# A change to a kernel

A Trainium2 kernel in Tile for eight cores. Each change is traced through the code before it is run; then its result is given, and at the end why.

## The inputs

From the reference program:

~~~python
kernel_name = 'mk_recurrent_d1_jaxref_r8_4fe92c'
~~~

The reference program's inputs, by name, type and shape, before any split over the cores:

~~~text
L0_attn_x: bfloat16 [8, 512, 128]
L0_attn_uv_w: bfloat16 [128, 256]
L0_attn_o_w: bfloat16 [128, 128]
L0_attn_rpe_pos_w: bfloat16 [1, 32]
L0_attn_rpe_ln_w: bfloat16 [3, 32]
L0_attn_rpe_ln_b: bfloat16 [3, 32]
L0_attn_rpe_fc_w: bfloat16 [3, 32, 32]
L0_attn_rpe_out_ln_w: bfloat16 [32]
L0_attn_rpe_out_ln_b: bfloat16 [32]
L0_attn_rpe_out_w: bfloat16 [32, 128]
L0_ffn_W1: bfloat16 [8, 128, 512]
L0_ffn_b1: bfloat16 [8, 512]
L0_ffn_W2: bfloat16 [8, 512, 128]
L0_ffn_b2: bfloat16 [8, 128]
L0_ffn_Wr: bfloat16 [128, 8]
L0_ffn_br: bfloat16 [8]
L0_ffn_gamma: bfloat16 [128]
L0_ffn_beta: bfloat16 [128]
~~~

## The kernel

This version passes the check below. Lines that stand in the diff are not repeated here, as marked.

~~~python
import ml_dtypes
import numpy as np
import concourse.bass as bass
from concourse import mybir
from concourse.libnrt import PhysicalAddress
from concourse.replica_groups import get_dma_mask_from_physical, logical_to_physical_core_id
F32 = mybir.dt.float32
BF = mybir.dt.bfloat16
U32 = mybir.dt.uint32
AF = mybir.ActivationFunctionType
# ... lines 11 to 18 stand in the diff
def _tables():
    idx = (4 * np.arange(128)[None, :] + np.arange(4)[:, None]).reshape(-1)
    k = idx.astype(np.float64) + 0.5
    def cs(rows):
        ang = 2 * np.pi * np.outer(rows, k) / 1024.0
        t = np.stack([np.cos(ang), np.sin(ang)], 1)
        t = t.reshape(4, 128, 2, 512).transpose(1, 0, 2, 3)
# ... lines 26 to 300 stand in the diff
                base = arm.logical - arm.logical % 8
                rank = arm.logical % 8
                phys = [logical_to_physical_core_id(base + r, arm.node_id_4, trn_type="TRN2") for r in range(8)]
                masks = [get_dma_mask_from_physical(p, phys[0]) for p in phys]
# ... lines 305 to 313 stand in the diff
~~~

## The check

Each version is built for the chip and then run in the instruction-level simulator with its race detector on. The run must end, and the outputs must be finite and agree with the reference within bounds. A version can fail by a data race, a semaphore race, a deadlock, NaN or inf, wrong values, a read of memory that it has not written, or a refusal by the build. The simulator fills memory that was never written with NaN and refuses most reads of bytes that still belong to an earlier tile. Tile gives a tile its slot at its first write; tiles of one tag take their slots in the order in which the code first writes them, while other ready work may be reordered; a deadlock over slots is found when the kernel is built.

## Change 1, to the kernel above

~~~diff
--- before.py
+++ after.py
@@ -11,8 +11,6 @@
 ALU = mybir.AluOpType
 AX = mybir.AxisListType
 ET = mybir.EngineType
-N = 512
-D = 128
 EPS = 1e-5
 def input_shard_spec():
     return {"L0_attn_x": (("core_a", "core_b", "hbm"), None, None)}
@@ -26,275 +24,382 @@
         return np.ascontiguousarray(t).astype(ml_dtypes.bfloat16)
     half = cs(idx + 0.5)
     whole = cs(idx.astype(np.float64))
+    whole = np.ascontiguousarray(whole.reshape(128, 4, 2, 2, 256).transpose(3, 0, 1, 2, 4))
     q = np.arange(128)
-    tab = np.zeros((8, 128, 2), np.float32)
+    pack = np.zeros((128, 64 + 24 + 8), np.float32)
+    pack[:, :64] = np.eye(128).astype(ml_dtypes.bfloat16).view(np.float32)
     for r in range(8):
         p = 4 * q + r // 2
         pos = p if r % 2 == 0 else -(p + 1)
-        tab[r, :, 0] = pos
-        tab[r, :, 1] = np.where(np.abs(pos) < 512, 0.99 ** np.abs(pos) / 512.0, 0.0)
-    return half, whole, tab
+        pack[:, 64 + 3 * r] = pos
+        pack[:, 65 + 3 * r] = pos.astype(np.float64) ** 2
+        pack[:, 66 + 3 * r] = np.where(np.abs(pos) < 512, 0.99 ** np.abs(pos) / 1024.0, 0.0)
+    pack[:, 88:96] = np.arange(8)[None, :]
+    return half, whole, pack
 def kernel(tc, ins, outs):
     nc = tc.nc
     out = outs[0]
-    half_np, whole_np, tab_np = _tables()
+    half_np, whole_np, pack_np = _tables()
     half_d = nc.inline_tensor(half_np, name="dft_half")
     whole_d = nc.inline_tensor(whole_np, name="dft_whole")
-    tab_d = nc.inline_tensor(tab_np, name="pos_tab")
-    ident_d = nc.inline_tensor(np.eye(128).astype(ml_dtypes.bfloat16), name="ident_tab")
+    pack_d = nc.inline_tensor(pack_np, name="const_pack")
     x = ins["L0_attn_x"]
     nosync = mybir.DependencyInfo(mybir.DependencyClass.NoSync, mybir.DependencyReason.DATA)
+    V, A, G, T, S = nc.vector, nc.scalar, nc.gpsimd, nc.tensor, nc.sync
     class Chain:
         def __init__(self):
             self.last = None
         def mm(self, *a, **k):
-            i = nc.tensor.matmul(*a, **k)
+            i = T.matmul(*a, **k)
             if self.last is not None:
                 tc.add_manual_dep(i.ins, self.last.ins.name, nosync, reason="bank order")
             self.last = i
             return i
-    with tc.sbuf_pool(name="sb", bufs=1) as sb, tc.psum_pool(name="ps", bufs=1) as ps:
-        xt = sb.tile([128, 4, D], BF, name="xt")
-        nc.sync.dma_start(out=xt[:], in_=x[0].rearrange("(p c) d -> p c d", p=128))
-        pid = nc.sync.partition_id()
-        tab = sb.tile([128, 2], F32, name="tab")
-        nc.sync.dma_start(out=tab[:], in_=tab_d[bass.ds(pid, 1), :, :].rearrange("r p t -> p (r t)"))
-        wrow = sb.tile([128, 32], BF, name="wrow")
-        nc.scalar.dma_start(out=wrow[:], in_=ins["L0_attn_rpe_pos_w"][:, :].to_broadcast([128, 32]))
-        lnp = sb.tile([32, 8], BF, name="lnp")
+    with (
+        tc.sbuf_pool(name="sb", bufs=1) as sb,
+        tc.psum_pool(name="ps", bufs=1) as ps,
+        tc.manual_schedule(engines={ET.PE, ET.Activation, ET.DVE, ET.Pool, ET.SP}),
+    ):
+        def st_(shape, dt, name):
+            return sb.tile(shape, dt, name=name)
+        def pt(shape, dt, name, tag):
+            return ps.tile(shape, dt, name=name, tag=tag)
+        xt = st_([128, 4, 128], BF, "xt")
+        S.dma_start(out=xt[:], in_=x[0].rearrange("(p c) d -> p c d", p=128))
+        pack = st_([128, 96], F32, "pack")
+        S.dma_start(out=pack[:], in_=pack_d[:, :])
+        wrow = st_([128, 32], BF, "wrow")
+        S.dma_start(out=wrow[:], in_=ins["L0_attn_rpe_pos_w"][:, :].to_broadcast([128, 32]))
+        wr = st_([128, 8], BF, "wr")
+        S.dma_start(out=wr[:], in_=ins["L0_ffn_Wr"][:, :])
+        uvw = st_([128, 256], BF, "uvw")
+        S.dma_start(out=uvw[:], in_=ins["L0_attn_uv_w"][:, :])
+        whole = [st_([128, 4, 2, 256], BF, f"whole{i}") for i in range(2)]
+        half = st_([128, 4, 2, 512], BF, "half")
+        for i in range(2):
+            S.dma_start(out=whole[i][:], in_=whole_d[i])
+        b1all = st_([128, 8, 4], BF, "b1all")
+        S.dma_start(out=b1all[:], in_=ins["L0_ffn_b1"][:, :].rearrange("e (p c) -> p e c", c=4))
+        S.dma_start(out=half[:, 0:2], in_=half_d[:, 0:2])
+        S.dma_start(out=half[:, 2:4], in_=half_d[:, 2:4])
+        fcw = st_([32, 3, 32], BF, "fcw")
+        A.dma_start(out=fcw[:], in_=ins["L0_attn_rpe_fc_w"][:, :, :].rearrange("l f g -> f l g"))
+        roww = st_([32, 128], BF, "roww")
+        A.dma_start(out=roww[:], in_=ins["L0_attn_rpe_out_w"][:, :])
+        A.preload_act_table(AF.Sqrt)
+        zero_row = st_([128, 512], BF, "zero_row")
+        G.memset(zero_row[:], 0.0)
+        lnp = st_([32, 8], BF, "lnp")
         with nc.allow_non_contiguous_dma(reason="small"):
-            nc.scalar.dma_start(out=lnp[:, 0:3], in_=ins["L0_attn_rpe_ln_w"][:, :].rearrange("l f -> f l"))
-            nc.scalar.dma_start(out=lnp[:, 4:7], in_=ins["L0_attn_rpe_ln_b"][:, :].rearrange("l f -> f l"))
-            nc.scalar.dma_start(out=lnp[:, 3:4], in_=ins["L0_attn_rpe_out_ln_w"][:].rearrange("(f o) -> f o", o=1))
-            nc.scalar.dma_start(out=lnp[:, 7:8], in_=ins["L0_attn_rpe_out_ln_b"][:].rearrange("(f o) -> f o", o=1))
-        fcw = sb.tile([32, 3, 32], BF, name="fcw")
-        nc.scalar.dma_start(out=fcw[:], in_=ins["L0_attn_rpe_fc_w"][:, :, :].rearrange("l f g -> f l g"))
-        roww = sb.tile([32, D], BF, name="roww")
-        nc.scalar.dma_start(out=roww[:], in_=ins["L0_attn_rpe_out_w"][:, :])
-        ident = sb.tile([128, 128], BF, name="ident")
-        nc.sync.dma_start(out=ident[:], in_=ident_d[:, :])
-        uvw = sb.tile([128, 256], BF, name="uvw")
-        nc.sync.dma_start(out=uvw[:], in_=ins["L0_attn_uv_w"][:, :])
-        wr = sb.tile([128, 8], BF, name="wr")
-        nc.sync.dma_start(out=wr[:], in_=ins["L0_ffn_Wr"][:, :])
-        br = sb.tile([128, 8], BF, name="br")
-        nc.sync.dma_start(out=br[:], in_=ins["L0_ffn_br"][:].rearrange("(o e) -> o e", o=1).to_broadcast([128, 8]))
-        ow = sb.tile([128, 128], BF, name="ow")
-        nc.sync.dma_start(out=ow[:], in_=ins["L0_attn_o_w"][:, :])
-        whole = sb.tile([128, 4, 2, 512], BF, name="whole")
-        half = sb.tile([128, 4, 2, 512], BF, name="half")
-        for c in range(4):
-            nc.sync.dma_start(out=whole[:, c], in_=whole_d[:, c])
-        for c in range(4):
-            nc.sync.dma_start(out=half[:, c], in_=half_d[:, c])
-        gam = sb.tile([128, 128], BF, name="gam")
-        bet = sb.tile([128, 128], BF, name="bet")
-        nc.sync.dma_start(out=gam[:], in_=ins["L0_ffn_gamma"][:].rearrange("(o e) -> o e", o=1).to_broadcast([128, 128]))
-        nc.sync.dma_start(out=bet[:], in_=ins["L0_ffn_beta"][:].rearrange("(o e) -> o e", o=1).to_broadcast([128, 128]))
-        mhalf = sb.tile([128, 8], F32, name="mhalf")
-        nc.gpsimd.memset(mhalf[:], -0.5)
-        ebase = sb.tile([128, 8], F32, name="ebase")
-        nc.gpsimd.memset(ebase[:], float(np.e))
-        ones_bf = sb.tile([128, 128], BF, name="ones_bf")
-        nc.gpsimd.memset(ones_bf[:], 1.0)
-        ones_row = sb.tile([1, 512], BF, name="ones_row")
-        nc.gpsimd.memset(ones_row[:], 1.0)
-        zero_row = sb.tile([1, 512], BF, name="zero_row")
-        nc.gpsimd.memset(zero_row[:], 0.0)
-        lnf = sb.tile([32, 8], F32, name="lnf")
-        nc.vector.tensor_copy(lnf[:], lnp[:])
-        wrf = sb.tile([128, 8], F32, name="wrf")
-        nc.vector.tensor_scalar(wrf[:], wr[:], 1.0 / 512.0, None, ALU.mult)
-        def rstd_of(dst, var, n, name):
-            ve = sb.tile([128, n], F32, name=name + "_ve")
-            nc.gpsimd.tensor_scalar(ve[:], var, EPS, None, ALU.add)
-            nc.gpsimd.tensor_tensor(dst, ve[:], mhalf[:, 0:n], ALU.pow)
-        st = sb.tile([128, 4, 6], F32, name="st")
-        mv = sb.tile([128, 4, 2], F32, name="mv")
-        for c in range(4):
-            nc.vector.bn_stats(st[:, c], xt[:, c])
-            nc.vector.bn_aggr(mv[:, c], st[:, c])
-        rn = sb.tile([128, 2, 4], F32, name="rn")
-        rstd_of(rn[:, 0], mv[:, :, 1], 4, "lnx")
-        nc.vector.scalar_tensor_tensor(rn[:, 1], mv[:, :, 0], -1.0, rn[:, 0], ALU.mult, ALU.mult)
-        xn = sb.tile([128, 4, D], BF, name="xn")
-        for c in range(4):
-            nc.vector.tensor_scalar(xn[:, c], xt[:, c], rn[:, 0, c : c + 1], rn[:, 1, c : c + 1], ALU.mult, ALU.add)
-        xnT_ps = ps.tile([128, 4, 128], BF, name="xnT_ps", tag="b1")
-        for c in range(4):
-            nc.tensor.transpose(xnT_ps[:, c], xn[:, c], ident[:])
-        xnT = sb.tile([128, 4, 128], BF, name="xnT")
-        nc.vector.tensor_copy(xnT[:], xnT_ps[:])
+            G.dma_start(out=lnp[:, 0:3], in_=ins["L0_attn_rpe_ln_w"][:, :].rearrange("l f -> f l"))
+            G.dma_start(out=lnp[:, 4:7], in_=ins["L0_attn_rpe_ln_b"][:, :].rearrange("l f -> f l"))
+            G.dma_start(out=lnp[:, 3:4], in_=ins["L0_attn_rpe_out_ln_w"][:].rearrange("(f o) -> f o", o=1))
+            G.dma_start(out=lnp[:, 7:8], in_=ins["L0_attn_rpe_out_ln_b"][:].rearrange("(f o) -> f o", o=1))
+        br = st_([1, 8], BF, "br")
+        G.dma_start(out=br[:], in_=ins["L0_ffn_br"][:].rearrange("(o e) -> o e", o=1))
+        mhalf = st_([128, 4], F32, "mhalf")
+        G.memset(mhalf[:], -0.5)
+        eps = st_([128, 1], F32, "eps")
+        V.memset(eps[:], EPS)
+        ones_bf = st_([128, 128], BF, "ones_bf")
+        V.memset(ones_bf[:], 1.0)
+        pid = V.partition_id()
+        ident = pack[:, 0:64].bitcast(BF)
+        iota8 = pack[:, 88:96]
+        wu = pt([128, 512], F32, "wu", "b5")
+        for _ in range(9):
+            T.matmul(wu[:], lhsT=zero_row[:, 0:128], rhs=zero_row[:], start=True, stop=True)
+        st = st_([128, 4, 6], F32, "st")
+        mv = st_([128, 4, 2], F32, "mv")
+        for c in range(4):
+            V.bn_stats(st[:, c], xt[:, c])
+        for c in range(4):
+            V.bn_aggr(mv[:, c], st[:, c])
+        sd = st_([128, 4], F32, "sd")
+        A.activation(sd[:], mv[:, :, 1], AF.Sqrt, bias=eps[:, 0:1])
+        A.preload_act_table(AF.Silu)
+        tab = st_([128, 3], F32, "tab")
+        V.tensor_copy(tab[:], pack[:, bass.ds(pid * 3 + 64, 3)])
+        wst = st_([128, 6], F32, "wst")
+        wmv = st_([128, 2], F32, "wmv")
+        V.bn_stats(wst[:], wrow[:])
+        V.bn_aggr(wmv[:], wst[:])
+        rr = [st_([128, 1], F32, f"rr{i}") for i in range(4)]
+        ve = [st_([128, 1], F32, f"ve{i}") for i in range(4)]
+        V.tensor_scalar(ve[0][:], tab[:, 1:2], wmv[:, 1:2], EPS, ALU.mult, ALU.add)
+        G.tensor_tensor(rr[0][:], ve[0][:], mhalf[:, 0:1], ALU.pow)
+        rn = st_([128, 2, 4], F32, "rn")
+        V.reciprocal(rn[:, 0], sd[:])
+        V.scalar_tensor_tensor(rn[:, 1], mv[:, :, 0], -1.0, rn[:, 0], ALU.mult, ALU.mult)
+        hl = st_([128, 2, 8], BF, "hl")
+        rn_f = rn[:].rearrange("p a c -> p (a c)")
+        V.tensor_copy(hl[:, 0], rn_f)
+        V.tensor_sub(hl[:, 1], rn_f, hl[:, 0])
+        m_ps = pt([128, 1], F32, "m_ps", "b7")
+        ch = Chain()
+        k = 0
+        for z in range(2):
+            for c in range(4):
+                ch.mm(m_ps[:], lhsT=xt[:, c], rhs=hl[:, z, c : c + 1], start=(k == 0), stop=False)
+                ch.mm(m_ps[:], lhsT=ones_bf[:], rhs=hl[:, z, 4 + c : 5 + c], start=False, stop=(k == 7))
+                k += 1
+        xn = st_([128, 4, 128], BF, "xn")
+        wrf = st_([128, 8], F32, "wrf")
+        V.tensor_scalar(wrf[:], wr[:], 1.0 / 512.0, None, ALU.mult)
+        V.tensor_scalar(xn[:, 0], xt[:, 0], rn[:, 0, 0:1], rn[:, 1, 0:1], ALU.mult, ALU.add)
+        wc = st_([128, 32], F32, "wc")
+        hn = [st_([128, 32], BF, f"hn{i}") for i in range(4)]
+        V.tensor_scalar(wc[:], wrow[:], wmv[:, 0:1], tab[:, 0:1], ALU.subtract, ALU.mult)
+        V.tensor_scalar(hn[0][:], wc[:], rr[0][:, 0:1], None, ALU.mult)
+        mb = st_([128, 1], F32, "mb")
+        V.tensor_copy(mb[:], m_ps[:])
+        lg_ps = pt([128, 8], F32, "lg_ps", "b7")
+        cl = Chain()
+        cl.mm(lg_ps[:], lhsT=mb[:].to_broadcast([128, 128]), rhs=wrf[:], start=True, stop=False)
+        cl.mm(lg_ps[:], lhsT=ones_bf[0:1, :], rhs=br[:], start=False, stop=True)
+        xnT_ps = pt([128, 4, 128], BF, "xnT_ps", "b1")
+        T.transpose(xnT_ps[:, 0], xn[:, 0], ident)
+        hT = [pt([32, 128], BF, f"hT{i}", "b0") for i in range(1)]
+        T.transpose(hT[0][:], hn[0][:], ident)
+        for c in range(1, 4):
+            V.tensor_scalar(xn[:, c], xt[:, c], rn[:, 0, c : c + 1], rn[:, 1, c : c + 1], ALU.mult, ALU.add)
+            T.transpose(xnT_ps[:, c], xn[:, c], ident)
+        lnf = st_([32, 8], F32, "lnf")
+        V.tensor_copy(lnf[:], lnp[:])
+        lnh = st_([32, 8], F32, "lnh")
+        a = [st_([32, 128], BF, f"a{i}") for i in range(4)]
+        A.activation(a[0][:], hT[0][:], AF.Silu, scale=lnf[:, 0:1], bias=lnf[:, 4:5])
+        lg = st_([128, 8], F32, "lg")
+        V.tensor_copy(lg[:], lg_ps[:])
+        ls = st_([128, 8], F32, "ls")
+        V.max(ls[:], lg[:])
+        ix = st_([128, 8], U32, "ix")
+        V.max_index(ix[:], ls[:], lg[:])
+        xnT = st_([128, 4, 128], BF, "xnT")
         xnT_f = xnT[:].rearrange("d c t -> d (c t)")
-        hl = sb.tile([128, 2, 8], BF, name="hl")
-        rn_f = rn[:].rearrange("p a c -> p (a c)")
-        nc.vector.tensor_copy(hl[:, 0], rn_f)
-        nc.vector.tensor_sub(hl[:, 1], rn_f, hl[:, 0])
-        m_ps = ps.tile([128, 1], F32, name="m_ps", tag="b7")
-        ch = Chain()
-        first = True
-        for c in range(4):
-            for z in range(2):
-                ch.mm(m_ps[:], lhsT=xt[:, c], rhs=hl[:, z, c : c + 1], start=first, stop=False)
-                first = False
-                ch.mm(m_ps[:], lhsT=ones_bf[:], rhs=hl[:, z, 4 + c : 5 + c], start=False, stop=(c == 3 and z == 1))
-        mb = sb.tile([128, 128], F32, name="mb")
-        nc.vector.tensor_copy(mb[:], m_ps[:].to_broadcast([128, 128]))
-        lg_ps = ps.tile([128, 8], F32, name="lg_ps", tag="b7")
-        nc.tensor.matmul(lg_ps[:], lhsT=mb[:], rhs=wrf[:], start=True, stop=True)
-        lg = sb.tile([128, 8], F32, name="lg")
-        nc.vector.tensor_add(lg[:], lg_ps[:], br[:])
-        ls = sb.tile([128, 8], F32, name="ls")
-        nc.vector.max(ls[:], lg[:])
-        ix = sb.tile([128, 8], U32, name="ix")
-        nc.vector.max_index(ix[:], ls[:], lg[:])
-        w1 = [sb.tile([128, 512], BF, name=f"w1_{k}") for k in range(2)]
-        w2 = [sb.tile([128, 4, 128], BF, name=f"w2_{k}") for k in range(2)]
-        b1 = [sb.tile([1, 512], BF, name=f"b1_{k}") for k in range(2)]
-        b2 = [sb.tile([1, 128], BF, name=f"b2_{k}") for k in range(2)]
+        V.tensor_copy(xnT[:], xnT_ps[:])
+        w1 = [st_([128, 512], BF, f"w1_{k}") for k in range(2)]
+        w2 = [st_([128, 4, 128], BF, f"w2_{k}") for k in range(2)]
+        b2 = [st_([1, 128], BF, f"b2_{k}") for k in range(2)]
+        ev = []
         for k in range(2):
-            e = nc.sync.value_load(ix[0:1, k : k + 1], min_val=0, max_val=7)
-            nc.sync.dma_start(out=w1[k][:], in_=ins["L0_ffn_W1"][bass.ds(e, 1), :, :].rearrange("e d f -> (e d) f"))
-            nc.sync.dma_start(out=b1[k][:], in_=ins["L0_ffn_b1"][bass.ds(e, 1), :])
-            nc.sync.dma_start(out=w2[k][:], in_=ins["L0_ffn_W2"][bass.ds(e, 1), :, :].rearrange("e (p c) d -> (e p) c d", p=128))
-            nc.sync.dma_start(out=b2[k][:], in_=ins["L0_ffn_b2"][bass.ds(e, 1), :])
-        dl = sb.tile([128, 8], F32, name="dl")
-        nc.vector.tensor_scalar(dl[:], ls[:], ls[:, 0:1], None, ALU.subtract)
-        ex = sb.tile([128, 8], F32, name="ex")
-        nc.gpsimd.tensor_tensor(ex[:], ebase[:], dl[:], ALU.pow)
-        zs = sb.tile([128, 1], F32, name="zs")
-        nc.vector.reduce_sum(zs[:], ex[:], axis=AX.X)
-        rz = sb.tile([128, 1], F32, name="rz")
-        nc.vector.reciprocal(rz[:], zs[:])
-        dd = sb.tile([128, 1], F32, name="dd")
-        nc.vector.tensor_scalar(dd[:], ex[:, 1:2], ex[:, 0:1], rz[:, 0:1], ALU.subtract, ALU.mult)
-        th = sb.tile([128, 1], F32, name="th")
-        nc.scalar.activation(th[:], dd[:], AF.Tanh, scale=0.5)
-        tw = sb.tile([128, 2], F32, name="tw")
-        nc.vector.tensor_scalar(tw[:, 0:1], th[:], -0.5, 0.5, ALU.mult, ALU.add)
-        nc.vector.tensor_scalar(tw[:, 1:2], th[:], 0.5, 0.5, ALU.mult, ALU.add)
-        u_ps = ps.tile([128, 512], F32, name="u_ps", tag="b2")
-        nc.tensor.matmul(u_ps[:], lhsT=uvw[:, 0:128], rhs=xnT_f, start=True, stop=True)
-        uT = sb.tile([128, 512], BF, name="uT")
-        v_ps = ps.tile([128, 4, 128], F32, name="v_ps", tag="b1")
-        for c in range(4):
-            nc.tensor.matmul(v_ps[:, c], lhsT=xnT[:, c], rhs=uvw[:, 128:256], start=True, stop=True)
-        v = sb.tile([128, 4, 128], BF, name="v")
-        nc.scalar.activation(v[:], v_ps[:], AF.Silu)
-        nc.scalar.activation(uT[:], u_ps[:], AF.Silu)
-        hcur = sb.tile([128, 32], F32, name="h0")
-        nc.vector.tensor_scalar(hcur[:], wrow[:], tab[:, 0:1], None, ALU.mult)
-        hsrc = hcur
-        tt_ps = None
-        for i in range(4):
-            rst = sb.tile([128, 6], F32, name=f"rst{i}")
-            rmv = sb.tile([128, 2], F32, name=f"rmv{i}")
-            nc.vector.bn_stats(rst[:], hsrc[:])
-            nc.vector.bn_aggr(rmv[:], rst[:])
-            rr = sb.tile([128, 1], F32, name=f"rr{i}")
-            rstd_of(rr[:], rmv[:, 1:2], 1, f"rp{i}")
-            hn = sb.tile([128, 32], BF, name=f"hn{i}")
-            nc.vector.tensor_scalar(hn[:], hsrc[:], rmv[:, 0:1], rr[:, 0:1], ALU.subtract, ALU.mult)
-            hT_ps = ps.tile([32, 128], BF, name=f"hT_ps{i}", tag="b0")
-            nc.tensor.transpose(hT_ps[:], hn[:], ident[:])
-            a = sb.tile([32, 128], BF, name=f"a{i}")
-            nc.scalar.activation(a[:], hT_ps[:], AF.Silu, scale=lnf[:, i : i + 1], bias=lnf[:, 4 + i : 5 + i])
-            if i < 3:
-                hsrc = ps.tile([128, 32], F32, name=f"h_ps{i}", tag="b0")
-                nc.tensor.matmul(hsrc[:], lhsT=a[:], rhs=fcw[:, i], start=True, stop=True)
-            else:
-                tt_ps = ps.tile([128, 128], F32, name="tt_ps", tag="b0")
-                nc.tensor.matmul(tt_ps[:], lhsT=a[:], rhs=roww[:], start=True, stop=True)
-        tmine = sb.tile([128, 128], BF, name="tmine")
-        nc.vector.tensor_scalar(tmine[:], tt_ps[:], tab[:, 1:2], None, ALU.mult)
-        tall = sb.tile([128, 8, 128], BF, name="tall")
+            e = S.value_load(ix[0:1, k : k + 1], min_val=0, max_val=7)
+            ev.append(e)
+            S.dma_start(out=w1[k][:], in_=ins["L0_ffn_W1"][bass.ds(e, 1), :, :].rearrange("e d f -> (e d) f"))
+        for k in range(2):
+            S.dma_start(out=w2[k][:], in_=ins["L0_ffn_W2"][bass.ds(ev[k], 1), :, :].rearrange("e (p c) d -> (e p) c d", p=128))
+        for k in range(2):
+            S.dma_start(out=b2[k][:], in_=ins["L0_ffn_b2"][bass.ds(ev[k], 1), :])
+        ow = st_([128, 128], BF, "ow")
+        S.dma_start(out=ow[:], in_=ins["L0_attn_o_w"][:, :])
+        gam = st_([128, 128], BF, "gam")
+        bet = st_([128, 128], BF, "bet")
+        S.dma_start(out=gam[:], in_=ins["L0_ffn_gamma"][:].rearrange("(o e) -> o e", o=1).to_broadcast([128, 128]))
+        S.dma_start(out=bet[:], in_=ins["L0_ffn_beta"][:].rearrange("(o e) -> o e", o=1).to_broadcast([128, 128]))
+        fs = st_([32, 3], F32, "fs")
+        V.reduce_sum(fs[:], fcw[:], axis=AX.X)
+        fn = st_([32, 3], F32, "fn")
+        V.tensor_scalar(fn[:], fs[:], -1.0 / 32.0, None, ALU.mult)
+        fcc = st_([32, 3, 32], BF, "fcc")
+        V.tensor_scalar(fcc[:, 0], fcw[:, 0], fn[:, 0:1], None, ALU.add)
+        h_cur = pt([128, 32], F32, "h1", "b0")
+        T.matmul(h_cur[:], lhsT=a[0][:], rhs=fcc[:, 0], start=True, stop=True)
+        v_ps = pt([128, 4, 128], F32, "v_ps", "b1")
+        for c in range(4):
+            T.matmul(v_ps[:, c], lhsT=xnT[:, c], rhs=uvw[:, 128:256], start=True, stop=True)
+        u_ps = pt([128, 512], F32, "u_ps", "b2")
+        T.matmul(u_ps[:], lhsT=uvw[:, 0:128], rhs=xnT_f, start=True, stop=True)
+        v = st_([128, 4, 128], BF, "v")
+        uT = st_([128, 512], BF, "uT")
+        A.activation(v[:], v_ps[:], AF.Silu)
+        scr = st_([128, 32], F32, "scr")
+        def rpe_norm(i, h):
+            hb = st_([128, 32], F32, f"hb{i}")
+            V.tensor_copy(hb[:], h[:])
+            V.tensor_tensor_reduce(scr[:], h[:], hb[:], 1.0 / 32.0, EPS, ALU.mult, ALU.add, ve[i][:])
+            G.tensor_tensor(rr[i][:], ve[i][:], mhalf[:, 0:1], ALU.pow)
+            V.tensor_scalar(hn[i][:], hb[:], rr[i][:, 0:1], None, ALU.mult)
+            t = pt([32, 128], BF, f"hT{i}", "b0")
+            T.transpose(t[:], hn[i][:], ident)
+            return t
+        def rpe_silu(i, t):
+            A.activation(a[i][:], t[:], AF.Silu, scale=lnf[:, i : i + 1], bias=lnf[:, 4 + i : 5 + i])
+        def rpe_tanh(i, t):
+            th = st_([32, 128], F32, f"rth{i}")
+            z = st_([32, 128], F32, f"rz{i}")
+            A.activation(th[:], t[:], AF.Tanh, scale=lnh[:, i : i + 1], bias=lnh[:, 4 + i : 5 + i])
+            V.tensor_scalar(z[:], t[:], lnf[:, i : i + 1], lnf[:, 4 + i : 5 + i], ALU.mult, ALU.add)
+            V.scalar_tensor_tensor(a[i][:], th[:], 1.0, z[:], ALU.add, ALU.mult)
+        vp = [pt([128, 2, 2, 128], F32, f"vp{i}", f"b{3 + i}") for i in range(2)]
+        vh = [st_([128, 2, 2, 128], BF, f"vh{i}") for i in range(2)]
+        vs = [st_([128, 2, 2, 128], BF, f"vs{i}") for i in range(2)]
+        def fwd(p, tabf, srcf, i, t, kc):
+            cz = Chain()
+            for c in range(4):
+                cz.mm(p[:, t, kc], lhsT=tabf(c, t, 2 * i + kc), rhs=srcf(t, c), start=(c == 0), stop=(c == 3))
+        def vfwd(i, t, kc):
+            fwd(vp[i], lambda c, t, kk: whole[i][:, c, t, kc * 128 : kc * 128 + 128], lambda t, c: v[:, c], i, t, kc)
+        t1 = rpe_norm(1, h_cur)
+        A.activation(uT[:], u_ps[:], AF.Silu)
+        rpe_silu(1, t1)
+        V.tensor_scalar(fcc[:, 1], fcw[:, 1], fn[:, 1:2], None, ALU.add)
+        V.tensor_scalar(fcc[:, 2], fcw[:, 2], fn[:, 2:3], 0.5, ALU.add, ALU.mult)
+        V.tensor_scalar(lnh[:], lnf[:], 0.5, None, ALU.mult)
+        vfwd(0, 0, 0)
+        vfwd(0, 1, 0)
+        h_cur = pt([128, 32], F32, "h2", "b0")
+        T.matmul(h_cur[:], lhsT=a[1][:], rhs=fcc[:, 1], start=True, stop=True)
+        A.preload_act_table(AF.Gelu)
+        vfwd(0, 0, 1)
+        vfwd(0, 1, 1)
+        nmax = st_([128, 1], F32, "nmax")
+        V.tensor_scalar(nmax[:], ls[:, 0:1], -0.5, None, ALU.mult)
+        rt = st_([128, 8], F32, "rt")
+        A.activation(rt[:], ls[:], AF.Tanh, scale=0.5, bias=nmax[:, 0:1])
+        ixf = st_([128, 2], F32, "ixf")
+        V.tensor_copy(ixf[:], ix[:, 0:2])
+        t2 = rpe_norm(2, h_cur)
+        oh = st_([128, 2, 8], F32, "oh")
+        V.tensor_tensor(oh[:], ixf[:].unsqueeze(2).to_broadcast([128, 2, 8]), iota8.unsqueeze(1).to_broadcast([128, 2, 8]), ALU.is_equal)
+        b1m = st_([128, 2, 4, 8], F32, "b1m")
+        b1s = st_([128, 2, 4], F32, "b1s")
+        b1v = b1all[:].rearrange("p e c -> p c e")
+        for k in range(2):
+            V.tensor_tensor(b1m[:, k], b1v, oh[:, k].unsqueeze(1).to_broadcast([128, 4, 8]), ALU.mult)
+        V.reduce_sum(b1s[:], b1m[:], axis=AX.X)
+        rpe_tanh(2, t2)
+        vfwd(1, 0, 0)
+        vfwd(1, 1, 0)
+        h_cur = pt([128, 32], F32, "h3", "b0")
+        T.matmul(h_cur[:], lhsT=a[2][:], rhs=fcc[:, 2], start=True, stop=True)
+        vfwd(1, 0, 1)
+        vfwd(1, 1, 1)
+        ra = st_([128, 8], F32, "ra")
+        V.tensor_scalar(ra[:], rt[:], -1.0, 1.0, ALU.mult, ALU.add)
+        rq = st_([128, 8], F32, "rq")
+        V.reciprocal(rq[:], ra[:])
+        t3 = rpe_norm(3, h_cur)
+        zs = st_([128, 1], F32, "zs")
+        V.reduce_sum(zs[:], rq[:], axis=AX.X)
+        V.tensor_scalar(zs[:], zs[:], -4.0, None, ALU.add)
+        rz = st_([128, 1], F32, "rz")
+        V.reciprocal(rz[:], zs[:])
+        dd = st_([128, 1], F32, "dd")
+        V.tensor_scalar(dd[:], rq[:, 1:2], -1.0, rz[:, 0:1], ALU.add, ALU.mult)
+        th = st_([128, 1], F32, "th")
+        A.activation(th[:], dd[:], AF.Tanh, scale=0.5)
+        rpe_tanh(3, t3)
+        tw = st_([128, 2], F32, "tw")
+        V.tensor_scalar(tw[:, 0:1], th[:], -0.5, 0.5, ALU.mult, ALU.add)
+        V.tensor_scalar(tw[:, 1:2], th[:], 0.5, 0.5, ALU.mult, ALU.add)
+        g_ps = pt([128, 4, 128], F32, "g_ps", "b7")
+        cy = Chain()
+        cy.mm(g_ps[:].rearrange("p c d -> p (c d)"), lhsT=zero_row[:, 0:128], rhs=zero_row[:], start=True, stop=False)
+        for c in range(4):
+            cy.mm(g_ps[:, c], lhsT=xnT[:, c], rhs=ident, start=False, stop=False)
+        w2s = [st_([128, 4, 128], BF, f"w2s_{k}") for k in range(2)]
+        hs = {}
+        def up(k, f):
+            h_ps = pt([128, 512], F32, f"hp_{k}_{f}", f"b{5 + f % 2}")
+            T.matmul(h_ps[:], lhsT=w1[k][:].rearrange("d (p c) -> d c p", c=4)[:, f], rhs=xnT_f, start=True, stop=True)
+            h = st_([128, 4, 128], BF, f"h_{k}_{f}")
+            A.activation(h[:].rearrange("p c t -> p (c t)"), h_ps[:], AF.Gelu, bias=b1s[:, k, f : f + 1])
+            hs[k, f] = h
+        def down(k, f):
+            for c in range(4):
+                cy.mm(g_ps[:, c], lhsT=hs[k, f][:, c], rhs=w2s[k][:, f], start=False, stop=False)
+        up(0, 0)
+        tt_ps = pt([128, 128], F32, "tt_ps", "b0")
+        T.matmul(tt_ps[:], lhsT=a[3][:], rhs=roww[:], start=True, stop=True)
+        tmine = st_([128, 128], BF, "tmine")
+        V.tensor_scalar(tmine[:], tt_ps[:], tab[:, 2:3], None, ALU.mult)
+        tall = st_([128, 8, 128], BF, "tall")
         with tc.collective(replica_groups=[list(range(8))], shared_outs=[tall[:]], sems=1) as cc:
             inc = cc.remote_dma_broadcast_einops(tall[:], tmine[:], remote_sem=cc.sems[0], repeat="R p f -> S p R f")
             cc.wait_inc(cc.sems[0], inc, acquire=[tall[:]])
+        for i in range(2):
+            V.tensor_copy(vh[i][:], vp[i][:])
+            for t in range(2):
+                V.tensor_copy(vs[i][:, t], vh[i][:, 1 - t])
+        up(0, 1)
+        for k in range(2):
+            V.tensor_scalar(w2s[k][:], w2[k][:], tw[:, k : k + 1], None, ALU.mult)
+        down(0, 0)
+        up(0, 2)
+        down(0, 1)
+        up(0, 3)
+        down(0, 2)
+        up(1, 0)
+        down(0, 3)
+        bt = st_([1, 128], F32, "bt")
+        V.tensor_scalar(bt[:], b2[0][:], tw[0:1, 0:1], None, ALU.mult)
+        bc = st_([1, 128], BF, "bc")
+        V.scalar_tensor_tensor(bc[:], b2[1][:], tw[0:1, 1:2], bt[:], ALU.mult, ALU.add)
+        up(1, 1)
+        cy.mm(g_ps[:], lhsT=ones_bf[0:1, :], rhs=bc[:].unsqueeze(1).to_broadcast([1, 4, 128]), start=False, stop=False)
+        down(1, 0)
+        up(1, 2)
+        down(1, 1)
+        up(1, 3)
+        down(1, 2)
+        for c in range(4):
+            cy.mm(g_ps[:, c], lhsT=hs[1, 3][:, c], rhs=w2s[1][:, 3], start=False, stop=(c == 3))
+        A.preload_act_table(AF.Silu)
         tv = tall[:].rearrange("p (c s) d -> p c s d", s=2)
-        ceo = sb.tile([128, 2, 4, 128], BF, name="ceo")
-        nc.vector.tensor_add(ceo[:, 0], tv[:, :, 0], tv[:, :, 1])
-        nc.vector.tensor_sub(ceo[:, 1], tv[:, :, 0], tv[:, :, 1])
-        def forward(src, tab_, tags, name):
-            res = []
+        ceo = st_([128, 2, 4, 128], BF, "ceo")
+        V.tensor_add(ceo[:, 0], tv[:, :, 0], tv[:, :, 1])
+        V.tensor_sub(ceo[:, 1], tv[:, :, 0], tv[:, :, 1])
+        ap_ = [pt([128, 2, 2, 128], F32, f"ap{i}", f"b{1 + i}") for i in range(2)]
+        ah = [st_([128, 2, 2, 128], BF, f"ah{i}") for i in range(2)]
+        for i in range(2):
             for t in range(2):
-                p = ps.tile([128, 4, 128], F32, name=f"{name}{t}", tag=tags[t])
-                cz = Chain()
-                for kc in range(4):
-                    for c in range(4):
-                        cz.mm(p[:, kc], lhsT=tab_[:, c, t, kc * 128 : kc * 128 + 128], rhs=src(t, c), start=(c == 0), stop=(c == 3))
-                res.append(p)
-            return res
-        vh_ps = forward(lambda t, c: v[:, c], whole, ("b3", "b4"), "vh_ps")
-        vh = [sb.tile([128, 4, 128], BF, name=f"vh{t}") for t in range(2)]
-        nc.vector.tensor_copy(vh[0][:], vh_ps[0][:])
-        nc.scalar.copy(vh[1][:], vh_ps[1][:])
-        ah_ps = forward(lambda t, c: ceo[:, t, c], half, ("b1", "b2"), "ah_ps")
-        ah = [sb.tile([128, 4, 128], BF, name=f"ah{t}") for t in range(2)]
-        nc.vector.tensor_copy(ah[0][:], ah_ps[0][:])
-        nc.scalar.copy(ah[1][:], ah_ps[1][:])
-        pr = [sb.tile([128, 4, 128], BF, name=f"pr{t}") for t in range(4)]
-        nc.vector.tensor_mul(pr[0][:], vh[0][:], ah[0][:])
-        nc.vector.tensor_mul(pr[1][:], vh[1][:], ah[1][:])
-        nc.gpsimd.tensor_mul(pr[2][:], vh[0][:], ah[1][:])
-        nc.vector.tensor_mul(pr[3][:], vh[1][:], ah[0][:])
-        yh = [sb.tile([128, 4, 128], BF, name=f"yh{t}") for t in range(2)]
-        nc.vector.tensor_sub(yh[0][:], pr[0][:], pr[1][:])
-        nc.vector.tensor_add(yh[1][:], pr[2][:], pr[3][:])
-        y_ps = ps.tile([128, 512], F32, name="y_ps", tag="b3")
+                for kc in range(2):
+                    fwd(ap_[i], lambda c, t, kk: half[:, c, t, kk * 128 : kk * 128 + 128], lambda t, c: ceo[:, t, c], i, t, kc)
+            A.copy(ah[i][:], ap_[i][:])
+        gst = st_([128, 4, 6], F32, "gst")
+        gmv = st_([128, 4, 2], F32, "gmv")
+        for c in range(4):
+            V.bn_stats(gst[:, c], g_ps[:, c])
+        for c in range(4):
+            V.bn_aggr(gmv[:, c], gst[:, c])
+        gr = st_([128, 4], F32, "gr")
+        gv = st_([128, 4], F32, "gv")
+        V.tensor_scalar(gv[:], gmv[:, :, 1], EPS, None, ALU.add)
+        G.tensor_tensor(gr[:], gv[:], mhalf[:], ALU.pow)
+        yh = [st_([128, 2, 2, 128], BF, f"yh{i}") for i in range(2)]
+        y_ps = pt([128, 512], F32, "y_ps", "b3")
         cz = Chain()
-        for t in range(2):
-            for c in range(4):
-                cz.mm(y_ps[:], lhsT=yh[t][:, c], rhs=half[:, c, t], start=(t == 0 and c == 0), stop=(t == 1 and c == 3))
-        zT = sb.tile([128, 512], BF, name="zT")
-        nc.vector.tensor_mul(zT[:], y_ps[:], uT[:])
-        s_ps = ps.tile([128, 4, 128], F32, name="s_ps", tag="b4")
-        for c in range(4):
-            nc.tensor.matmul(s_ps[:, c], lhsT=zT[:, c * 128 : c * 128 + 128], rhs=ow[:], start=True, stop=True)
-        g_ps = ps.tile([128, 4, 128], F32, name="g_ps", tag="b7")
-        cy = Chain()
-        cy.mm(g_ps[:].rearrange("p c d -> p (c d)"), lhsT=zero_row[:, 0:128], rhs=zero_row[:], start=True, stop=False)
-        for c in range(4):
-            cy.mm(g_ps[:, c], lhsT=xnT[:, c], rhs=ident[:], start=False, stop=False)
-        for k in range(2):
-            w2s = sb.tile([128, 4, 128], BF, name=f"w2s_{k}")
-            nc.vector.tensor_scalar(w2s[:], w2[k][:], tw[:, k : k + 1], None, ALU.mult)
-            for f in range(4):
-                h_ps = ps.tile([128, 512], F32, name=f"h_ps_{k}_{f}", tag=f"b{5 + f % 2}")
-                hc = Chain()
-                hc.mm(h_ps[:], lhsT=w1[k][:].rearrange("d (p c) -> d c p", c=4)[:, f], rhs=xnT_f, start=True, stop=False)
-                hc.mm(h_ps[:], lhsT=b1[k][:].rearrange("d (p c) -> d c p", c=4)[:, f], rhs=ones_row[:], start=False, stop=True)
-                h = sb.tile([128, 4, 128], BF, name=f"h_{k}_{f}")
-                nc.scalar.activation(h[:].rearrange("p c t -> p (c t)"), h_ps[:], AF.Gelu)
-                for c in range(4):
-                    cy.mm(g_ps[:, c], lhsT=h[:, c], rhs=w2s[:, f], start=False, stop=False)
-        bt = sb.tile([1, 128], F32, name="bt")
-        nc.vector.tensor_scalar(bt[:], b2[0][:], tw[0:1, 0:1], None, ALU.mult)
-        bc = sb.tile([1, 4, 128], BF, name="bc")
-        for c in range(4):
-            nc.vector.scalar_tensor_tensor(bc[:, c], b2[1][:], tw[0:1, 1:2], bt[:], ALU.mult, ALU.add)
-        cy.mm(g_ps[:].rearrange("p c d -> p (c d)"), lhsT=ones_row[:, 0:128], rhs=bc[:].rearrange("p c d -> p (c d)"), start=False, stop=True)
-        gst = sb.tile([128, 4, 6], F32, name="gst")
-        gmv = sb.tile([128, 4, 2], F32, name="gmv")
-        for c in range(4):
-            nc.vector.bn_stats(gst[:, c], g_ps[:, c])
-            nc.vector.bn_aggr(gmv[:, c], gst[:, c])
-        gr = sb.tile([128, 4], F32, name="gr")
-        rstd_of(gr[:], gmv[:, :, 1], 4, "lng")
-        gn = sb.tile([128, 4, 128], BF, name="gn")
-        for c in range(4):
-            nc.vector.tensor_scalar(gn[:, c], g_ps[:, c], gmv[:, c, 0:1], gr[:, c : c + 1], ALU.subtract, ALU.mult)
-        gm = sb.tile([128, 4, 128], BF, name="gm")
-        nc.vector.tensor_mul(gm[:], gn[:], gam[:].unsqueeze(1).to_broadcast([128, 4, 128]))
-        gb = sb.tile([128, 4, 128], BF, name="gb")
-        nc.vector.tensor_add(gb[:], gm[:], bet[:].unsqueeze(1).to_broadcast([128, 4, 128]))
-        gs = sb.tile([128, 4, 128], BF, name="gs")
-        nc.scalar.activation(gs[:], gb[:], AF.Silu)
-        sg = sb.tile([128, 4, 128], F32, name="sg")
-        nc.vector.tensor_mul(sg[:], s_ps[:], gs[:])
-        o = sb.tile([128, 4, 128], BF, name="o")
-        nc.vector.tensor_add(o[:], sg[:], xt[:])
-        oall = sb.tile([128, 8, 512], BF, name="oall")
+        for i in range(2):
+            P = st_([128, 2, 2, 128], BF, f"P{i}")
+            Q = st_([128, 2, 2, 128], BF, f"Q{i}")
+            V.tensor_mul(P[:], vh[i][:], ah[i][:])
+            V.tensor_mul(Q[:], vs[i][:], ah[i][:])
+            V.tensor_sub(yh[i][:, 0], P[:, 0], P[:, 1])
+            V.tensor_add(yh[i][:, 1], Q[:, 0], Q[:, 1])
+            for kc in range(2):
+                for t in range(2):
+                    cz.mm(y_ps[:], lhsT=yh[i][:, t, kc], rhs=half[:, 2 * i + kc, t], start=(i + kc + t == 0), stop=(i + kc + t == 3))
+        gn = st_([128, 4, 128], BF, "gn")
+        gnb = st_([128, 4], F32, "gnb")
+        V.scalar_tensor_tensor(gnb[:], gmv[:, :, 0], -1.0, gr[:], ALU.mult, ALU.mult)
+        for c in range(4):
+            A.activation(gn[:, c], g_ps[:, c], AF.Identity, scale=gr[:, c : c + 1], bias=gnb[:, c : c + 1])
+        gm = st_([128, 4, 128], BF, "gm")
+        V.tensor_mul(gm[:], gn[:], gam[:].unsqueeze(1).to_broadcast([128, 4, 128]))
+        gb = st_([128, 4, 128], BF, "gb")
+        V.tensor_add(gb[:], gm[:], bet[:].unsqueeze(1).to_broadcast([128, 4, 128]))
+        gs = st_([128, 4, 128], BF, "gs")
+        A.activation(gs[:], gb[:], AF.Silu)
+        zT = st_([128, 512], BF, "zT")
+        V.tensor_mul(zT[:], y_ps[:], uT[:])
+        s_ps = pt([128, 4, 128], F32, "s_ps", "b4")
+        for c in range(4):
+            T.matmul(s_ps[:, c], lhsT=zT[:, c * 128 : c * 128 + 128], rhs=ow[:], start=True, stop=True)
+        sg = st_([128, 4, 128], F32, "sg")
+        V.tensor_mul(sg[:], s_ps[:], gs[:])
+        o = st_([128, 4, 128], BF, "o")
+        V.tensor_add(o[:], sg[:], xt[:])
+        oall = st_([128, 8, 512], BF, "oall")
         o_f = o[:].rearrange("p c d -> p (c d)")
         with tc.collective(replica_groups=[list(range(8))], shared_outs=[oall[:]], sems=7) as cc:
             for arm in tc.SwitchCoreId([ET.Pool, ET.SP], n=256):
@@ -305,9 +410,9 @@
                 dst = PhysicalAddress.from_phys(phys[0])
                 if rank == 0:
                     cc.wait_entry_barrier(synchronizes=[oall[:]])
-                    nc.sync.dma_start(out=out[0].rearrange("(p c) d -> p (c d)", p=128), in_=o_f)
+                    S.dma_start(out=out[0].rearrange("(p c) d -> p (c d)", p=128), in_=o_f)
                     for r in range(1, 8):
                         cc.wait_inc(cc.sems[r - 1], bin(masks[r]).count("1"), acquire=[oall[:, r]])
-                        nc.sync.dma_start(out=out[r].rearrange("(p c) d -> p (c d)", p=128), in_=oall[:, r])
+                        S.dma_start(out=out[r].rearrange("(p c) d -> p (c d)", p=128), in_=oall[:, r])
                 else:
                     cc.remote_dma(oall[:, rank], o_f, remote_sem=cc.sems[rank - 1], pid=dst.pnc, routing_id=arm.pa.rid, dma_engine_mask=masks[rank])
~~~

### Trace

1. The hunks in order.
- N and D go.
- `_tables` splits `whole` into two halves and merges the identity, position columns and an iota into `pack` [128,96] F32.
- The kernel body is rewritten under `tc.manual_schedule` for five engines: new DMA placement, tags b0 to b7 reused, a centred-weight norm, tanh-built SiLU and softmax, a b1 bias by one-hot, and w2/down interleaving.
- The output hunk only renames `nc.sync` to `S`.

2. Are N and D still read? The printed remainder of `_tables`, `input_shard_spec` and the output hunk use literals only. Closed.

3. `pack` layout. `eye(128)` in bf16 viewed as float32 is [128,64] and fills columns 0 to 63. `ident = pack[:, 0:64].bitcast(BF)` returns [128,128]. For r=0 the columns are 64, 65, 66; for r=7 they are 85, 86, 87; the iota is 88 to 95. `bass.ds(pid * 3 + 64, 3)` reaches 85..87 at pid 7, inside 96. One DMA writes all of `pack` before the first V or PE read, so nothing is unwritten.

4. `whole`: [128,4,2,512] becomes (128,4,2,2,256), then transpose(3,0,1,2,4) gives [2,128,4,2,256]. `whole[i][:, c, t, kc*128 : kc*128+128]` is old column (2i+kc)*128. `fwd` ignores `kk` for v and uses kk = 2i+kc for `half`. Trips (0,0), (0,1) and (1,1) give blocks 0, 1 and 3, as before.

5. With in-order engines, can a slot wait close a cycle? It is enough that a tile's first write follows the predecessor's last access in code.
- b0: hT0 (read by a[0]), h1 (read by hb1 and the reduce), hT1 (a[1]), h2, hT2 (tanh and z), h3, hT3 (tanh and z), tt_ps. Each first write follows those reads.
- b1: xnT_ps, copied to `xnT`; v_ps, read by `A.activation(v...)`; ap0. b2: u_ps, read into uT; ap1.
- b3: vp0, copied by V, then y_ps. b4: vp1, then s_ps.
- b5: wu (PE only), hp_0_0, hp_0_2, hp_1_0, hp_1_2; b6 takes odd f. `up(0,2)` follows the Gelu of (0,0).
- b7: m_ps, copied to mb, lg_ps, copied to lg, g_ps.

All data edges also point backwards in code: `down(0,0)` comes after w2s, and w2s after tw. No cycle.

6. Does A collide with V in one bank? In `rpe_tanh` A reads `t[:]` for tanh while V reads `t[:]` for z, both in b0. The Trainium skill's PSUM page says two different engines on one bank and quadrant collide, reads included. The two reads are of one tile, and Tile's bank tracker orders any same-bank pair of engines within a tensor. `g_ps` is read by V bn_stats and then by A, with gr and gnb between them. Closed.

7. Accumulation groups. In `m_ps`, k=0 starts; z=1, c=3 stops at k=7. In `lg_ps` an F32 matmul starts and a bf16 matmul adds br over one partition. `fwd` groups run one after another in one bank; a start clears bits, not finished data. In `y_ps`, i+kc+t is 0 only at the first trip and 3 only at the last. `g_ps` starts with a full-bank zero matmul and all others use start=False; no other group uses b7 meanwhile. The only stop is on block 3: is the read of blocks 0 to 2 early? The PSUM page gives last_mm no observable effect on hardware and says that hardware allows a synchronised read mid-group; here bn_stats waits on all the matmuls into `g_ps`, the one with the stop included.

8. First norm. Old: h = w·pos. The mean is pos·mean(w), the variance pos²·var(w). `ve[0]` = tab[:,1]·var + EPS, and hn0 = (w − mean)·pos·rstd. Equal. At pos 0, ve is EPS and finite.

9. Later norms. `fs` sums fcw over g, `fn` is −sum/32, and fcc rows sum to about zero, so h has zero mean up to bf16 rounding. The reduce starts at EPS and adds h·hb/32: var + EPS. One input is PSUM and the other SBUF, which is allowed. hn uses hb·rr without a mean; equal within rounding.

10. `rpe_tanh`: (tanh(z/2)+1)·z is 2·silu(z). For i=2, `fcc[:, 2]` carries 0.5. For i=3, the table divides by 1024 instead of 512. `lnh` is written before tanh 2. Both doublings cancel.

11. Softmax: t = tanh((l−l0)/2), rq = 1/(1−t), and exp is 2rq−1. The sum of eight is 2Σrq−8, so zs = Σrq−4 is half of it. dd = (rq1−1)/zs equals (ex1−ex0)/Z. Since t ≤ 0, ra is at least 1: no inf.

12. b1: `b1all[p,e,c]` is b1[e,4p+c]; the one-hot on `ixf` against 0..7 selects e, and the reduce over the last axis leaves [128,2,4]. Hidden partition p of block f is column 4p+f by w1's rearrange. The bias matches. `ix` is the same on every partition, because mb is broadcast as lhsT over 128 columns.

13. Products: P0−P1 = v0a0−v1a1; vs swaps t, so Q0+Q1 = v1a0+v0a1. Same as before. `gnb` = −mean·gr with Identity gives (g−mean)·gr.

14. Engines. Pool does memset, pow on SBUF tiles and DMA only; no PSUM operand. `sd` uses Sqrt, then a V reciprocal, as the skill's ScalarE page advises over Rsqrt. lnp columns 0:3, 3, 4:7 and 7 are all written before `lnf` reads eight. br is [1,8] and read at one partition.

15. Collectives: sems 1 and 7, increments and waits keep their numbers. `tmine` is written before the broadcast, and `tall` is read after the acquire. `ev[0]` is loaded before w1[0] and reused for w2 and b2 with the same index.

16. No fault is found. The riskiest new access is the pair of A and V reads of hT2 and hT3 in b0, closed by Tile's bank ordering within a tile. What remains is builder acceptance of the dynamic column slice, the stride-0 F32 lhsT and `tensor_tensor_reduce`, on which the Trainium skill does not say. The forecast is that the version passes.

Verdict before the run: it passes the check (chance of passing: 75 in 100).

### Result

The version was refused by the build.

~~~text
ValueError: add_manual_dep: a NoSync edge I-190 (traced at kernel.py:65) -> I-189 (traced at kernel.py:65) (reason: bank order) is not allowed inside a manual_schedule() region
~~~

## Trying a fix

The message says that a NoSync edge from I-190 to I-189, reason "bank order", is not allowed inside a manual_schedule() region. That reason stands only in `Chain.mm`, whose first call adds no edge because `self.last` is None; a second call asks `tc.add_manual_dep` to tie its matmul to the previous one. The change set this off by opening `tc.manual_schedule(engines={ET.PE, ...})` around the whole body while `Chain` kept that call. The first printed chain is the one on `m_ps`, so likely its second matmul is I-190. Each later chain has the same slip. A repair that keeps this region has to keep TensorE's accumulation order without the edge. The region already names `ET.PE`, and the matmuls are traced in the intended order, so dropping the request in the helper mends every chain at once.

~~~diff
--- before.py
+++ after.py
@@ -52,6 +52,4 @@
         def mm(self, *a, **k):
             i = T.matmul(*a, **k)
-            if self.last is not None:
-                tc.add_manual_dep(i.ins, self.last.ins.name, nosync, reason="bank order")
             self.last = i
             return i
~~~

With the edge gone, no printed call asks for a manual dependency, and the in-order TensorE stream keeps each starting matmul ahead of those that add to it. The risk is a second fault that the refusal hid: the dynamic slice of `pack`, `tensor_tensor_reduce`, and the collectives inside the manual region are still untried. The slot order and the arithmetic look sound, which makes a pass likelier than not. Chance of passing: 72 in 100.

The patched version passed the check.

The run confirms that the refusal is gone and that the matmul order passes without the edge; the patched version was not run on a chip. The patch cures the fault. `nosync` and `self.last` stay, now unused. The forecast calls the dynamic slice of `pack` "still untried", but `V.tensor_copy(tab[:], pack[:, bass.ds(pid * 3 + 64, 3)])` stands before the `m_ps` chain and was already traced; only later build stages were untried for it.

## Why change 1 failed

The rule comes from the message: the build refuses a NoSync edge made with `add_manual_dep` inside a `manual_schedule()` region that lists all five engines, as this one does.

The kernel before the change held the same call and passed because it had no such region. In the patched version the matmul order is left to code order on PE, which the region lists, and the check passes with no edge.

On a chip. The build refuses this version, so no program exists and nothing reaches a chip.

The trace in hindsight. No step visited the line `tc.add_manual_dep(i.ins, self.last.ins.name, nosync, reason="bank order")`. Step 1 names `tc.manual_schedule` but not the kept class, although the diff prints `i = T.matmul(*a, **k)` changed two lines above that line. Step 7 checked the chains for flags, operand types, bank use and the read of `g_ps`, but not for the edge that `Chain.mm` adds. Step 5 took "in-order engines" as given, an assumption about the region; setting it beside an edge whose purpose is to steer the scheduler would have shown that two ordering mechanisms now met. Step 16 listed builder doubts (dynamic slice, stride-0 F32 `lhsT`, `tensor_tensor_reduce`) and omitted this call; the patched version keeps all three and passes.

The exact prohibition appears in no printed text before the message, so the code supports a strong suspicion, not proof.

Step 14 says Pool does memset, pow and DMA "only"; that leaves out the switch of the output collective, `tc.SwitchCoreId([ET.Pool, ET.SP], n=256)`, which also lists Pool. Its point that Pool has no PSUM operand stands. Step 14 also misreports the page it cites: the advice there in place of Rsqrt is a VectorE reciprocal followed by Sqrt, while the code takes Sqrt first and the reciprocal after. Neither slip bears on the refusal.

To carry over. When a change wraps existing code in a `manual_schedule` region for all five engines, check each kept helper for scheduler calls such as `add_manual_dep` with a NoSync edge: the message shows that the build refuses that edge there.
